# A change to a kernel

A Trainium2 kernel in raw Bass. Each change is traced through the code before it is run; then its result is given, and at the end why.

## The inputs

The reference program's inputs, by name, type and shape:

~~~text
x: float32 [16, 256, 256]
ctx_1024: float32 [16, 256, 256]
L0_attn_Wq: float32 [256, 256]
L0_attn_Wk: float32 [256, 256]
L0_attn_Wv: float32 [256, 256]
L0_attn_Wb: float32 [256, 16]
L0_attn_Wo: float32 [256, 256]
L0_attn_Wfd: float32 [256, 16]
L0_attn_bfd: float32 [16]
L0_attn_Wsd: float32 [256, 16]
L0_attn_bsd: float32 [16]
L0_attn_Wtf1: float32 [16, 8]
L0_attn_btf1: float32 [8]
L0_attn_Wtf2: float32 [8, 1]
L0_attn_btf2: float32 [1]
L0_xattn_wq: float32 [256, 256]
L0_xattn_wk: float32 [256, 256]
L0_xattn_wv: float32 [256, 256]
L0_xattn_wo_w: float32 [256, 256]
L0_xattn_wo_b: float32 [256]
L0_ffn_in_proj_w: float32 [4, 768, 256]
L0_ffn_in_proj_b: float32 [4, 768]
L0_ffn_out_proj_w: float32 [4, 256, 256]
L0_ffn_out_proj_b: float32 [4, 256]
L0_ffn_ln1_w: float32 [4, 256]
L0_ffn_ln1_b: float32 [4, 256]
L0_ffn_lin1_w: float32 [4, 1024, 256]
L0_ffn_lin1_b: float32 [4, 1024]
L0_ffn_lin2_w: float32 [4, 256, 1024]
L0_ffn_lin2_b: float32 [4, 256]
L0_ffn_ln2_w: float32 [4, 256]
L0_ffn_ln2_b: float32 [4, 256]
L0_ffn_gate_w: float32 [4, 256]
L0_ffn_gate_b: float32 [4]
L1_attn_W_qkv: float32 [256, 768]
L1_xattn_igate_kernel: float32 [768, 4]
L1_xattn_igate_bias: float32 [4]
L1_xattn_fgate_kernel: float32 [768, 4]
L1_xattn_fgate_bias: float32 [4]
L1_xattn_outnorm_scale: float32 [256]
L1_ffn_gate_w: float32 [32, 256]
L1_ffn_gate_bias: float32 [32]
L1_ffn_expert_gate: float32 [32, 128, 256]
L1_ffn_expert_up: float32 [32, 128, 256]
L1_ffn_expert_down: float32 [32, 256, 128]
L1_ffn_shared_gate: float32 [256, 256]
L1_ffn_shared_up: float32 [256, 256]
L1_ffn_shared_down: float32 [256, 256]
~~~

## The kernel

This version passes the check below. Parts that the changes do not touch are left out, as marked.

~~~python
from contextlib import ExitStack
import concourse.bass as bass
from concourse import mybir
F32 = mybir.dt.float32
BF16 = mybir.dt.bfloat16
U32 = mybir.dt.uint32
F32R = mybir.dt.float32r
ALU = mybir.AluOpType
ACT = mybir.ActivationFunctionType
AX = mybir.AxisListType
P = 128
BATCH, SEQ, DIM = 16, 256, 256
HEADS, HD = 16, 16
KT = DIM // P
PAIRS = BATCH // 2
TILES = 4
TOK = TILES * P
WINDOW = 64
EXPERTS0, DFF = 4, 1024
FB = DFF // P
EXPERTS1, INNER = 32, 128
ALL_EXPERTS = EXPERTS1 + 2
LN_EPS = 1e-5
MASKED = -1e30
FAR = -3e38
UNITS = 2 * HEADS
QUADS = UNITS // 4
PROBS = 6
BLOCKS = HEADS // 2
class Signal:
    def __init__(self, ctx, nc, name, per, base=0):
        self.sem = ctx.enter_context(nc.semaphore(name))
        self.per = per
        self.base = base
    def __call__(self, it, k):
        return self.sem, it * self.per + (self.base + k)
    def after(self, iterations, per=None):
        later = Signal.__new__(Signal)
        later.sem, later.per, later.base = self.sem, self.per if per is None else per, self.base + iterations * self.per
        return later
def build(nc, d, out):
    with ExitStack() as ctx:
        def sb(name, shape, dt=F32):
            return ctx.enter_context(nc.sbuf_tensor(name, shape, dt))
        def signal(name, per, base=0):
            return Signal(ctx, nc, name, per, base)
        PS = ctx.enter_context(nc.psum_tensor("PS", [P, 8, 512], F32))
        xs = {n: nc.dram_tensor(f"scratch_{n}", (32 * P, DIM), F32).ap() for n in ("x2", "x3", "x5")}
        xsT = {n: nc.dram_tensor(f"scratch_{n}T", (DIM, 32 * P), F32).ap() for n in ("x2", "x3", "x5")}
        route_dram = nc.dram_tensor("scratch_route", (32 * P, ALL_EXPERTS), F32).ap()
        identity = sb("identity", [P, P])
        identity16 = sb("identity16", [P, P], BF16)
        ones = sb("ones", [P, P])
        after = sb("after", [P, P])
# ... lines 55 to 65 left out
        cT = sb("cT", [P, KT, TOK])
        qT = sb("qT", [P, KT, TOK])
        kT = sb("kT", [P, KT, TOK])
        q_high, q_low, k_high, k_low = (sb(n, [P, KT, TOK], F32R) for n in ("q_high", "q_low", "k_high", "k_low"))
        stack_q = sb("stack_q", [P, 2, 4, P], F32R)
        stack_k = sb("stack_k", [P, 2, 4, P], F32R)
        pick_head = sb("pick_head", [P, HEADS, P], F32R)
        V1 = sb("V1", [P, TILES, HEADS, 32])
        prob = sb("prob", [P, PROBS, 2, SEQ])
        neg_max = sb("neg_max", [P, 2, HEADS])
        max_split = sb("max_split", [P, 2, P], F32R)
        maxT = sb("maxT", [P, 2, SEQ], F32R)
        inv_sum = sb("inv_sum", [P, 2, 2, HEADS])
        o = sb("o", [P, TILES, DIM])
# ... lines 80 to 92 left out
        dve_chain = ctx.enter_context(nc.semaphore("dve_chain"))
        pool_chain = ctx.enter_context(nc.semaphore("pool_chain"))
        links = {}
        def link(eng, chain, ins):
            links[eng] = links.get(eng, 0) + 1
            ins.then_inc(chain, 1)
            eng.wait_ge(chain, links[eng])
        def restart(eng, chain):
            eng.sem_clear(chain)
            links[eng] = 0
        def tokens(t):
            return slice(t * P, (t + 1) * P)
        def attention_signals():
            return {k: signal(f"att_{k}", n) for k, n in
                    (("input", 1), ("high", KT), ("low", KT), ("stacked", 2 * BLOCKS), ("q", BLOCKS), ("k", BLOCKS),
                     ("scores", UNITS), ("max", UNITS), ("maxsplit", 2), ("maxturned", 2), ("maxT", 2),
                     ("scoresT", UNITS), ("exp", UNITS), ("pv", QUADS), ("outT", 2), ("outturned", 2), ("normed", 2))}
        def stack_bank(n):
            return 2 + n % 6
        def pe_attention(pe, it, a, mask):
            def stack(g):
                if g % 4 == 0:
                    pe.wait_ge(*a["low"](it, g // 4 + 1))
                for n in (2 * g, 2 * g + 1):
                    if g >= 3:
                        pe.wait_ge(*a[("q", "k")[n % 2]](it, g - 2))
                    high, low, place = ((q_high, q_low, stack_q), (k_high, k_low, stack_k))[n % 2]
                    bank = stack_bank(n)
                    pe.matmul(PS[:, bank, :], place[:, 0, g % 4, :], high[:, g // 4, :], start=True, stop=False)
                    pe.matmul(PS[:, bank, :], place[:, 1, g % 4, :], low[:, g // 4, :], start=False, stop=True)\
                        .then_inc(a["stacked"].sem, 1)
            def scores(n):
                s, h = n // HEADS, n % HEADS
                g, r = h // 2, 64 * (h % 2)
                if n >= 2:
                    pe.wait_ge(*a["max"](it, n - 1))
                if mask is not None:
                    pe.matmul(PS[:, h % 2, :], identity16[:, :], mask[:, :, :], start=True, stop=False)
                for qt in range(2):
                    last = pe.matmul(PS[:, h % 2, qt * SEQ:(qt + 1) * SEQ],
                                     stacked_q[r:r + 64, g, s * SEQ + qt * P:s * SEQ + (qt + 1) * P],
                                     stacked_k[r:r + 64, g, s * SEQ:(s + 1) * SEQ], start=(mask is None),
                                     stop=(mask is None or qt == 1))
                last.then_inc(a["scores"].sem, 1)
            def scores_t(n):
                s, h = n // HEADS, n % HEADS
                g, r = h // 2, 64 * (h % 2)
                bank = 2 + h % 2
                if n >= 2:
                    pe.wait_ge(*a["exp"](it, n - 1))
                if mask is not None:
                    pe.matmul(PS[:, bank, :], identity16[:, :], mask[:, :, :], start=True, stop=False)
                pe.matmul(PS[:, bank, :].rearrange("p (k q) -> p k q", k=2), pick_head[r:r + 64, h, :],
                          maxT[r:r + 64, s, :].unsqueeze(1).to_broadcast([64, 2, SEQ]), start=(mask is None), stop=False)
                for kt in range(2):
                    last = pe.matmul(PS[:, bank, kt * SEQ:(kt + 1) * SEQ],
                                     stacked_k[r:r + 64, g, s * SEQ + kt * P:s * SEQ + (kt + 1) * P],
                                     stacked_q[r:r + 64, g, s * SEQ:(s + 1) * SEQ], start=False, stop=(kt == 1))
                last.then_inc(a["scoresT"].sem, 1)
            def values(quad):
                pe.wait_ge(*a["exp"](it, 4 * quad + 4))
                for kt in range(2):
                    for n in range(4 * quad, 4 * quad + 4):
                        s, h = n // HEADS, n % HEADS
                        last = pe.matmul(PS[32 * (h % 4):32 * (h % 4) + 32, 4 + 2 * s + h // 8,
                                            (h // 4 % 2) * SEQ:(h // 4 % 2 + 1) * SEQ],
                                         V1[:, 2 * s + kt, h, :], prob[:, n % PROBS, kt, :], start=(kt == 0), stop=(kt == 1))
                last.then_inc(a["pv"].sem, 1)
            def turn_max(s):
                pe.wait_ge(*a["maxsplit"](it, s + 1))
                for qt in range(2):
                    last = pe.transpose(PS[:, 4 + 2 * s, qt * P:(qt + 1) * P],
                                        max_split[:, qt, :].bitcast(F32), identity[:, :])
                last.then_inc(a["maxturned"].sem, 1)
            def turn_out(s):
                pe.wait_ge(*a["outT"](it, s + 1))
                for qt in range(2):
                    for g in range(4):
                        last = pe.transpose(PS[:, 4 + 2 * s + qt, g * P:(g + 1) * P],
                                            outT[:, g, qt * P:(qt + 1) * P], identity[:, :])
                last.then_inc(a["outturned"].sem, 1)
            for g in range(BLOCKS + 2):
                if g < BLOCKS:
                    stack(g)
                if g >= 2:
                    pe.wait_ge(*a["k"](it, g - 1))
                    scores(2 * g - 4)
                    scores(2 * g - 3)
            turn_max(0)
            scores(HEADS)
            scores(HEADS + 1)
            pe.wait_ge(*a["maxT"](it, 1))
            for i in range(0, HEADS, 2):
                if i > 0:
                    scores(HEADS + i)
                scores_t(i)
                if i > 0:
                    scores(HEADS + i + 1)
                scores_t(i + 1)
                if i % 4 == 0 and i > 0:
                    values(i // 4 - 1)
            turn_max(1)
            values(QUADS // 2 - 1)
            pe.wait_ge(*a["maxT"](it, 2))
            for i in range(0, HEADS, 2):
                scores_t(HEADS + i)
                scores_t(HEADS + i + 1)
                if i % 4 == 0 and i > 0:
                    values(QUADS // 2 + i // 4 - 1)
                if i == 10:
                    turn_out(0)
            values(QUADS - 1)
            turn_out(1)
        def act_attention(act, it, a):
            act.wait_ge(*a["input"](it, 1))
            for ki in range(KT):
                act.activation(q_high[:, ki, :], qT[:, ki, :], ACT.Copy)
                act.activation(k_high[:, ki, :], kT[:, ki, :], ACT.Copy).then_inc(a["high"].sem, 1)
            for n in range(2 * BLOCKS):
                act.wait_ge(*a["stacked"](it, n + 1))
                dst, done = ((stacked_q, "q"), (stacked_k, "k"))[n % 2]
                act.activation(dst[:, n // 2, :], PS[:, stack_bank(n), :], ACT.Copy).then_inc(a[done].sem, 1)
            for n in range(UNITS):
                act.wait_ge(*a["scoresT"](it, n + 1))
                if n >= PROBS:
                    act.wait_ge(*a["pv"](it, (n - PROBS) // 4 + 1))
                act.activation(prob[:, n % PROBS, :, :].rearrange("p k q -> p (k q)"), PS[:, 2 + n % 2, :], ACT.Exp)\
                    .then_inc(a["exp"].sem, 1)
                if n == HEADS + 6:
                    act.wait_ge(*a["pv"](it, QUADS // 2))
                    act.activation(oT[:, :, :], PS[:, 4:6, :], ACT.Copy)\
                        .then_inc(a["outT"].sem, 1)
            act.wait_ge(*a["pv"](it, QUADS))
            act.wait_ge(*a["outturned"](it, 1))
            act.activation(oT[:, :, :], PS[:, 6:8, :], ACT.Copy)\
                .then_inc(a["outT"].sem, 1)
        def dve_attention(dve, it, a):
            for ki in range(KT):
                dve.wait_ge(*a["high"](it, ki + 1))
                dve.tensor_tensor(q_low[:, ki, :], qT[:, ki, :], q_high[:, ki, :].bitcast(F32), ALU.subtract)
                dve.tensor_tensor(k_low[:, ki, :], kT[:, ki, :], k_high[:, ki, :].bitcast(F32), ALU.subtract)\
                    .then_inc(a["low"].sem, 1)
            for n in range(UNITS):
                s, h = n // HEADS, n % HEADS
                dve.wait_ge(*a["scores"](it, n + 1))
                dve.tensor_reduce(neg_max[:, :, h], PS[:, h % 2, :].rearrange("p (q k) -> p q k", q=2),
                                  AX.X, ALU.max, negate=True).then_inc(a["max"].sem, 1)
                if h == HEADS - 1:
                    dve.wait_ge(*a["max"](it, n + 1))
                    split = max_split[:, :, :].rearrange("p q (w r) -> p q w r", w=2)
                    twice = neg_max[:, :, :].unsqueeze(2).to_broadcast([P, 2, 2, HEADS])
                    link(dve, dve_chain, dve.tensor_copy(split[:, :, :, 0:HEADS], twice))
                    dve.tensor_tensor(split[:, :, :, HEADS:32], twice, split[:, :, :, 0:HEADS].bitcast(F32), ALU.subtract)\
                        .then_inc(a["maxsplit"].sem, 1)
                    dve.wait_ge(*a["maxturned"](it, s + 1))
                    dve.tensor_copy(maxT[:, s, :], PS[:, 4 + 2 * s, 0:SEQ]).then_inc(a["maxT"].sem, 1)
            for s in range(2):
                dve.wait_ge(*a["outturned"](it, s + 1))
                heads = PS[:, 4 + 2 * s:6 + 2 * s, :].rearrange("p q (h e) -> p q h e", e=32)
                link(dve, dve_chain, dve.reciprocal(inv_sum[:, s, :, :], heads[:, :, :, HD]))
                dve.tensor_tensor(o[:, 2 * s:2 * s + 2, :].rearrange("p q (h e) -> p q h e", e=HD), heads[:, :, :, 0:HD],
                                  inv_sum[:, s, :, :].unsqueeze(3).to_broadcast([P, 2, HEADS, HD]), ALU.mult)\
                    .then_inc(a["normed"].sem, 1)
        def pe_turn(pe, src, bank, tiles=TILES):
            for t in range(tiles):
                for ki in range(KT):
                    last = pe.transpose(PS[:, bank + t // 2, ((t % 2) * 2 + ki) * P:((t % 2) * 2 + ki + 1) * P],
                                        src[:, t, ki * P:(ki + 1) * P], identity[:, :])
            return last
        def act_turned(act, dst, bank, tiles=TILES):
            for b in range(tiles // 2):
                last = act.activation(
                    dst[:, :, 2 * b * P:(2 * b + 2) * P].rearrange("p k (t j) -> p t k j", t=2),
                    PS[:, bank + b, :].rearrange("p (t k j) -> p t k j", t=2, k=2), ACT.Copy)
            return last
        def dve_stats(dve, src, ready, tiles=TILES):
            for t in range(tiles):
                ins = dve.bn_stats(stats[:, t, :], src[:, t, :])
            link(dve, dve_chain, ins)
            for t in range(tiles):
                ins = dve.bn_aggr(mv[:, t, :], stats[:, t, :])
            link(dve, dve_chain, ins)
            dve.tensor_scalar(var_eps[:, 0:tiles], mv[:, 0:tiles, 1], LN_EPS, None, ALU.add).then_inc(ready.sem, 1)
        def dve_normalise(dve, dst, src, tiles=TILES):
            for t in range(tiles):
                ins = dve.tensor_scalar(dst[:, t, :], src[:, t, :], mv[:, t, 0:1], rstd[:, t:t + 1],
                                        ALU.subtract, ALU.mult)
            return ins
        def pool_rstd(pool, it, var_ready, rstd_ready, k=1, tiles=TILES):
            pool.wait_ge(*var_ready(it, k))
            pool.tensor_tensor(rstd[:, 0:tiles], var_eps[:, 0:tiles], minus_half[:, 0:tiles], ALU.pow).then_inc(rstd_ready.sem, 1)
        attention_buffers, phase1_buffers, phase2_buffers = ExitStack(), ExitStack(), ExitStack()
        stacked_q, stacked_k = (attention_buffers.enter_context(nc.sbuf_tensor(n, [P, BLOCKS, TOK], F32R))
                                for n in ("stacked_q", "stacked_k"))
        attention_buffers.close()
        STACKED = 2 * BLOCKS * TOK
        sb1 = lambda name, shape, dt=F32: phase1_buffers.enter_context(nc.sbuf_tensor(name, shape, dt))
        big = sb1("big", [P, TILES, 512])
        kw = big[:, :, :].rearrange("p t (f d) -> p t f d", f=2)
        qk = sb1("qk", [P, TILES, 512])
# ... lines 293 to 345 left out
        mask_stage = [big[:, n, :].rearrange("p (t k) -> p t k", t=2) for n in range(2)]
        stack_stage = [qkT[:, 2 * n:2 * n + 2, :].rearrange("p n (g r) -> p n g r", g=4) for n in range(2)]
        X1_WEIGHTS = [(wqk, "wqk"), (wvg, "wvg"), (wo, "wo"), (xwq, "xwq"), (xwk, "xwk"), (xwv, "xwv"), (xwo, "xwo"),
                      (wtf1, "wtf1"), (wtf2, "wtf2"), (gate0, "gate0"), (gate0_bias, "gate0_bias"),
                      (decay_bias, "decay_bias"), (btf1, "btf1"), (btf2, "btf2"), (wo_b, "wo_b"),
                      (cosT, "cosT"), (sinT, "sinT"), (stack_stage[0], "stack_q"), (stack_stage[1], "stack_k"),
                      (qk, "pick_head"),
                      (block_diag, "block_diag"), (identity, "identity"),
                      (after, "after"), (upto, "upto"), (mask_stage[0], "window_mask"), (mask_stage[1], "causal_mask")]
        WEIGHTS1 = 16 * len(X1_WEIGHTS)
        def rows(ap, it, n):
            return ap[bass.ds(it * (n * P), n * P), :].rearrange("(t p) f -> p t f", p=P)
        def columns(ap, it, n):
            return ap[:, bass.ds(it * n * P, n * P)].rearrange("(k p) t -> p k t", p=P)
        def sp_load1(sp, it):
            sp.dma_start(xT[:, :, :], columns(d["xT"], it, TILES)).then_inc(in1.sem, 16)
            sp.dma_start(cT[:, :, :], columns(d["ctxT"], it, TILES)).then_inc(in1.sem, 16)
            sp.dma_start(x[:, :, :], rows(d["x"], it, TILES)).then_inc(in1.sem, 16)
        def sp_store1(sp, it):
            sp.wait_ge(*one["x2"](it, 1))
            sp.dma_start(rows(xs["x2"], it, TILES), y[:, :, :]).then_inc(stored1.sem, 16)
            sp.wait_ge(*one["x2T"](it, 1))
            sp.dma_start(columns(xsT["x2"], it, TILES), yT[:, :, :]).then_inc(stored1.sem, 16)
        def sp_phase1(sp):
            sp.sem_inc(stored1.sem, 32)
            for dst, name in X1_WEIGHTS:
                sp.dma_start(dst[tuple(slice(None) for _ in dst.shape)], d[name]).then_inc(weights_loaded.sem, 16)
            sp_load1(sp, 0)
            with sp.Fori(0, PAIRS - 1) as it:
                sp.wait_ge(*one["x1"](it, 1))
                sp.wait_ge(*one["kv"](it, 1))
                sp_load1(sp, it + 1)
                sp_store1(sp, it)
            sp_store1(sp, PAIRS - 1)
            sp.wait_ge(*stored1(PAIRS - 1, 32))
# ... lines 381 to 535 left out
        def dve_phase1(dve):
            dve.wait_ge(weights_loaded.sem, WEIGHTS1)
            link(dve, dve_chain, dve.memset(V1[:, :, :, :], 0.0))
            dve.memset(V1[:, :, :, HD:HD + 1], 1.0)
            for n, dst in enumerate((stack_q, stack_k)):
                dve.tensor_copy(dst[:, :, :, :], stack_stage[n])
            dve.tensor_copy(pick_head[:, :, :].rearrange("p h k -> p (h k)"),
                            qk[:, :, :].rearrange("p t f -> p (t f)"))
            dve.memset(max_split[:, :, :].bitcast(F32), 0.0)
            dve.memset(logits8[:, :, :], FAR)
            dve.tensor_scalar(nbtf1[:, :], btf1[:, :], -1.0, None, ALU.mult)
            link(dve, dve_chain, dve.tensor_scalar(nbtf2[:, :], btf2[:, :], -1.0, None, ALU.mult))
            dve.memset(eps6[:, :], 1e-6)
            dve.tensor_copy(window_mask[:, :, :], mask_stage[0])
            dve.tensor_copy(causal_mask[:, :, :], mask_stage[1])
            dve.tensor_copy(identity16[:, :], identity[:, :])
            dve.memset(mean_col[:, :], 1.0 / SEQ)
            dve.memset(minus_half[:, :], -0.5)
            dve.memset(ones[:, :], 1.0).then_inc(consts_ready.sem, 1)
            dve.wait_ge(*consts_ready(0, 1))
            with dve.Fori(0, PAIRS) as it:
                restart(dve, dve_chain)
                heads = lambda ap: ap.rearrange("p t (h e) -> p t h e", e=HD)
                spread = lambda ap: ap.unsqueeze(3).to_broadcast([P, TILES, HEADS, HD])
                dve.wait_ge(*one["qkvg"](it, 1))
                dve.tensor_tensor(gate_sb[:, :, :], PS[:, 4:8, DIM:DIM + 48],
                                  decay_bias[:, :].unsqueeze(1).to_broadcast([P, TILES, 48]),
                                  ALU.add).then_inc(one["gz"].sem, 1)
                dve.wait_ge(*one["sq"](it, 1))
                link(dve, dve_chain, dve.tensor_reduce(sumsq[:, :], big[:, :, :].rearrange("p t (h e) -> p (t h) e", e=HD),
                                                       AX.X, ALU.add))
                dve.tensor_scalar(sumsq[:, :], sumsq[:, :], 1e-24, None, ALU.max).then_inc(one["sumsq"].sem, 1)
                dve.wait_ge(*one["gexp"](it, 1))
                link(dve, dve_chain, dve.tensor_scalar(gate_exp[:, :, :], gate_exp[:, :, :], 1.0, None, ALU.add))
# ... lines 570 to 573 left out
                link(dve, dve_chain, dve.tensor_tensor(
                    qk[:, :, :].rearrange("p t (h e) -> p (t h) e", e=HD),
                    PS[:, 0:4, :].rearrange("p t (h e) -> p (t h) e", e=HD),
                    inv_norm[:, :].unsqueeze(2).to_broadcast([P, P, HD]), ALU.mult))
# ... lines 578 to 620 left out
                def rope(pa, pb, scale, dst):
                    for sign, first, second, blk in ((ALU.subtract, cosT, sinT, 0), (ALU.add, sinT, cosT, 1)):
                        dve.scalar_tensor_tensor(out=rope_a[:, :], in0=pa, scalar=scale, in1=first[:, :],
                                                 op0=ALU.mult, op1=ALU.mult)
                        link(dve, dve_chain, dve.scalar_tensor_tensor(out=rope_b[:, :], in0=pb, scalar=scale,
                                                                      in1=second[:, :], op0=ALU.mult, op1=ALU.mult))
                        link(dve, dve_chain, dve.tensor_tensor(dst[:, blk, :], rope_a[:, :], rope_b[:, :], sign))
# ... lines 628 to 669 left out
        def pool_phase1(pool):
            pool.wait_ge(weights_loaded.sem, WEIGHTS1)
            pool.wait_ge(*consts_ready(0, 1))
            with pool.Fori(0, PAIRS) as it:
                pool.wait_ge(*one["sumsq"](it, 1))
                pool.tensor_tensor(inv_norm[:, :], sumsq[:, :], minus_half[:, :], ALU.pow).then_inc(one["rnorm"].sem, 1)
                pool_rstd(pool, it, one["var"], one["rstd"])
                pool.wait_ge(*one["x1"](it, 1))
                pool.tensor_tensor(xb[:, :, :], xn[:, :, :], wo_b[:, :].unsqueeze(1).to_broadcast([P, TILES, DIM]),
                                   ALU.add).then_inc(one["x1b"].sem, 1)
                pool_rstd(pool, it, one["var"], one["rstd"], 2)
        phase1_buffers.close()
        ctx.enter_context(phase2_buffers)
        sb2 = lambda name, shape, dt=F32: phase2_buffers.enter_context(nc.sbuf_tensor(name, shape, dt))
        hT = sb2("hT", [P, 2, FB, SEQ])
        sb2("under_stacked2", [P, STACKED - 2 * FB * SEQ])
        W_QKV, W_OUT, W_UP, W_DOWN = 2 * 768 + DIM + 4, 2 * DIM + 3 * DIM, KT * DFF + FB, FB * DIM + 3 * DIM
# ... lines 687 to 700 left out
        PIECES = (("qkv", w_qkv, "f_qkv"), ("out", w_out, "f_out"), ("up", w_up, "f_up"), ("down", w_down, "f_down"))
        def sp_piece(sp, it, expert, n):
            name, dst, src = PIECES[n]
            for e in range(2):
                sp.dma_start(dst[:, e, :], d[src][bass.ds(expert[e], 1), :, :].rearrange("a p n -> p (a n)"))\
                    .then_inc(loaded2[name].sem, 16)
        def sp_experts(sp, it):
            return [sp.value_load(expert_index[0:1, bass.ds(it * 2 + e, 1)], min_val=0, max_val=EXPERTS0 - 1)
                    for e in range(2)]
        def sp_store2(sp, it):
            sp.wait_ge(*two["x3"](it, 1))
            sp.dma_start(rows(xs["x3"], it, 2), y[:, 0:2, :]).then_inc(stored2.sem, 16)
            sp.wait_ge(*two["x3T"](it, 1))
            sp.dma_start(columns(xsT["x3"], it, 2), yT[:, :, 0:SEQ]).then_inc(stored2.sem, 16)
# ... lines 715 to 825 left out
                def scale_shift(w, start):
                    for e in range(2):
                        last = dve.tensor_tensor(halves(xn, e), halves(xn, e), row(w, e, start), ALU.mult)
                    link(dve, dve_chain, last)
                    for e in range(2):
                        last = dve.tensor_tensor(halves(xn, e), halves(xn, e), row(w, e, start + DIM), ALU.add)
                    return last
# ... lines 833 to 890 left out
        sb3 = lambda name, shape, dt=F32: phase3_buffers.enter_context(nc.sbuf_tensor(name, shape, dt))
        NH, DH = 4, 64
        SLOT_HEADS = (0, 2, 1, 3)
        GROUPS = 4
# ... lines 895 to 917 left out
        CT = sb3("CT", [P, 2, NH, SEQ])
# ... lines 919 to 946 left out
        def sp_load3(sp, it):
            sp.dma_start(xT[:, :, :], columns(xsT["x3"], it, TILES)).then_inc(in3.sem, 16)
            sp.dma_start(x[:, :, :], rows(xs["x3"], it, TILES)).then_inc(in3.sem, 16)
            sp.dma_start(cT[:, :, :], columns(d["ctxT"], it, TILES)).then_inc(in3.sem, 16)
            sp.dma_start(c[:, :, :], rows(d["ctx"], it, TILES)).then_inc(in3.sem, 16)
        def sp_store3(sp, it):
            sp.wait_ge(*three["x5"](it, 1))
            sp.dma_start(rows(xs["x5"], it, TILES), y[:, :, :]).then_inc(stored3.sem, 16)
            sp.wait_ge(*three["x5T"](it, 1))
            sp.dma_start(columns(xsT["x5"], it, TILES), yT[:, :, :]).then_inc(stored3.sem, 16)
            sp.wait_ge(*three["route"](it, 1))
            sp.dma_start(rows(route_dram, it, TILES), route[:, :, :]).then_inc(stored3.sem, 16)
        def sp_phase3(sp):
            for dst, name in W3:
                sp.dma_start(dst[tuple(slice(None) for _ in dst.shape)], d[name]).then_inc(weights_loaded.sem, 16)
            sp_load3(sp, 0)
            with sp.Fori(0, PAIRS - 1) as it:
                sp.wait_ge(*three["h"](it, 4))
                sp_load3(sp, it + 1)
                sp_store3(sp, it)
            sp_store3(sp, PAIRS - 1)
            sp.wait_ge(*stored3(PAIRS - 1, 48))
        def width(t):
            return (t % 2 + 1) * P
        def pe_phase3(pe):
            pe.wait_ge(weights_loaded.sem, WEIGHTS1 + 16 * len(W3))
            with pe.Fori(0, PAIRS) as it:
# ... lines 974 to 984 left out
                for t in range(TILES):
                    s, w = t // 2, width(t)
                    pe.matmul(PS[:, t, 0:w], identity16[:, :], causal_mask[:, t % 2, 0:w], start=True, stop=False)
                    for ki in range(KT):
                        last = pe.matmul(PS[:, t, 0:w], qT[:, ki, tokens(t)], kT[:, ki, s * SEQ:s * SEQ + w],
                                         start=False, stop=(ki == 1))
                    last.then_inc(three["scores"].sem, 1)
                pe.wait_ge(*three["v"](it, 1))
                for s in range(2):
# ... lines 994 to 1071 left out
        def act_phase3(act):
            with act.Fori(0, PAIRS) as it:
# ... lines 1074 to 1076 left out
                for t in range(TILES):
                    act.wait_ge(*three["max"](it, t + 1))
                    act.activation(aprob[:, t, 0:width(t)], PS[:, t, 0:width(t)], ACT.Exp, bias=neg_max3[:, t:t + 1],
                                   accum_out=row_sum[:, t:t + 1]).then_inc(three["exp"].sem, 1)
# ... lines 1081 to 1091 left out
                def mix_exp(t):
                    act.wait_ge(*three["run"](it, t + 1))
                    if t >= 2:
                        act.wait_ge(*three["C"](it, t - 1))
                    for slot, h in enumerate(SLOT_HEADS):
                        src = PS[:, 4 * (t % 2) + slot // 2, (slot % 2) * SEQ:(slot % 2) * SEQ + width(t)]
                        last = act.activation(Dm[:, t % 2, slot, 0:width(t)], src, ACT.Exp, bias=neg_run[:, t, h:h + 1])
                    last.then_inc(three["D"].sem, 1)
# ... lines 1100 to 1118 left out
        def dve_phase3(dve):
# ... lines 1120 to 1124 left out
            with dve.Fori(0, PAIRS) as it:
                restart(dve, dve_chain)
                def chained(ins):
                    link(dve, dve_chain, ins)
# ... lines 1129 to 1131 left out
                for t in range(TILES):
                    dve.wait_ge(*three["scores"](it, t + 1))
                    dve.tensor_reduce(neg_max3[:, t:t + 1], PS[:, t, 0:width(t)], AX.X, ALU.max, negate=True)\
                        .then_inc(three["max"].sem, 1)
                dve.wait_ge(*three["exp"](it, 4))
                chained(dve.reciprocal(row_sum[:, :], row_sum[:, :]))
# ... lines 1138 to 1150 left out
                dve.scalar_tensor_tensor(out=abs_f[:, :, :], in0=forget, scalar=-1.0, in1=forget,
                                         op0=ALU.mult, op1=ALU.max).then_inc(three["abs"].sem, 1)
                chained(dve.tensor_scalar(min_f[:, :, :], forget, 0.0, None, ALU.min))
                dve.wait_ge(*three["flog"](it, 1))
# ... lines 1155 to 1161 left out
                def mix_max(t):
                    dve.wait_ge(*three["ab"](it, t + 1))
                    base = 4 * (t % 2)
                    src = PS[:, base:base + 2, :].rearrange("p b (h k) -> p b h k", h=2)[:, :, :, 0:width(t)]
                    dve.tensor_reduce(by_slot(neg_run[:, t, :]), src, AX.X, ALU.max, negate=True).then_inc(three["run"].sem, 1)
                def mix_c(t):
                    dve.wait_ge(*three["D"](it, t + 1))
                    if t >= 2:
                        dve.wait_ge(*three["Cturned"](it, t - 1))
                    base = 4 * (t % 2) + 2
                    src = PS[:, base:base + 2, :].rearrange("p b (h k) -> p (b h) k", h=2)[:, :, 0:width(t)]
                    dst = Cm[:, t % 2, :, 0:width(t)]
                    dve.scalar_tensor_tensor(out=dst, in0=src, scalar=float(DH) ** -0.5, in1=Dm[:, t % 2, :, 0:width(t)],
                                             op0=ALU.mult, op1=ALU.mult).then_inc(three["C"].sem, 1)
                    dve.wait_ge(*three["C"](it, t + 1))
                    chained(dve.tensor_reduce(by_slot(row_C[:, t, :]), dst.rearrange("p (b h) k -> p b h k", b=2),
                                              AX.X, ALU.add))
# ... lines 1179 to 1200 left out
                chained(dve.tensor_scalar(hmean[:, :], hmean[:, :], 1.0 / DH, None, ALU.mult))
                dve.tensor_tensor(per_head, per_head, spread(hmean[:, :]), ALU.subtract).then_inc(three["hc"].sem, 1)
                dve.wait_ge(*three["hsq"](it, 1))
                chained(dve.tensor_reduce(hvar[:, :], hsq[:, :, :].rearrange("p t (h e) -> p (t h) e", h=NH), AX.X, ALU.add))
# ... lines 1205 to 1253 left out
        def pool_phase3(pool):
            with pool.Fori(0, PAIRS) as it:
                pool_rstd(pool, it, three["var"], three["rstd"], 1)
                pool.wait_ge(*three["hvar"](it, 1))
                pool.tensor_tensor(hvar[:, :], hvar[:, :], minus_half[:, 0:TILES * NH], ALU.pow)\
                    .then_inc(three["hrstd"].sem, 1)
                pool_rstd(pool, it, three["var"], three["rstd"], 2)
        phase3_buffers.close()
        sb4 = lambda name, shape, dt=F32: ctx.enter_context(nc.sbuf_tensor(name, shape, dt))
        NT = BATCH * SEQ // P
        NG = NT // TILES
        W_EXPERT = 2 * KT * INNER + DIM
# ... lines 1266 to 1273 left out
        STEPS = 2 * NG
# ... lines 1275 to 1300 left out
                def up(n):
                    j, g = n // NG, n % NG
                    if g == 0:
                        pe.wait_ge(*expert_loaded[j](it, 16))
                    pe.wait_ge(*four["hidden"](it, n - 1))
                    for m in range(2):
                        for ki in range(KT):
                            col = (ki * 2 + m) * INNER
                            last = pe.matmul(PS[:, 2 * (n % 2) + m, :], w_expert[:, j, col:col + INNER],
                                             xT4[:, ki, g * TOK:(g + 1) * TOK], start=(ki == 0), stop=(ki == 1))
                    last.then_inc(four["gu"].sem, 1)
                def down(n):
                    j = n // NG
                    pe.wait_ge(*four["hidden"](it, n + 1))
                    pe.wait_ge(*four["added"](it, n - 1))
                    for t in range(TILES):
                        last = pe.matmul(PS[:, 4 + 2 * (n % 2) + t // 2, (t % 2) * DIM:(t % 2 + 1) * DIM],
                                         hT4[:, n % 2, tokens(t)], w_expert[:, j, 2 * KT * INNER:],
                                         start=True, stop=True)
                    last.then_inc(four["down"].sem, 1)
# ... lines 1321 to 1325 left out
        def act_phase4(act):
            with act.Fori(0, ALL_EXPERTS // 2) as it:
                for n in range(STEPS):
                    act.wait_ge(*four["gu"](it, n + 1))
                    act.wait_ge(*four["hidden"](it, n - 1))
                    act.activation(silu_g[:, n % 2, :], PS[:, 2 * (n % 2), :], ACT.Silu).then_inc(four["silu"].sem, 1)
# ... lines 1332 to 1336 left out
                def hidden(n):
                    dve.wait_ge(*four["silu"](it, n + 1))
                    if n >= 2:
                        dve.wait_ge(*four["down"](it, n - 1))
                    dve.tensor_tensor(hT4[:, n % 2, :], silu_g[:, n % 2, :], PS[:, 2 * (n % 2) + 1, :], ALU.mult)\
                        .then_inc(four["hidden"].sem, 1)
                def add(n):
                    j, g = n // NG, n % NG
                    dve.wait_ge(*four["down"](it, n + 1))
                    for t in range(TILES):
                        tile = TILES * g + t
                        last = dve.scalar_tensor_tensor(
                            out=acc[:, tile, :], in0=PS[:, 4 + 2 * (n % 2) + t // 2, (t % 2) * DIM:(t % 2 + 1) * DIM],
                            scalar=route4[:, tile, bass.ds(it * 2 + j, 1)], in1=acc[:, tile, :],
                            op0=ALU.mult, op1=ALU.add)
                    last.then_inc(four["added"].sem, 1)
# ... lines 1353 to 1366 left out
        def pool_phase4(pool):
            with pool.Fori(0, NG) as g:
                pool_rstd(pool, g, four_ln["var"], four_ln["rstd"])
        block = ctx.enter_context(nc.Block())
        @block.sync
        def _(sp):
            sp_phase1(sp)
            sp_phase2(sp)
            sp_phase3(sp)
            sp_phase4(sp)
        @block.tensor
        def _(pe):
            pe_phase1(pe)
            pe_phase2(pe)
            pe_phase3(pe)
            pe_phase4(pe)
        @block.scalar
        def _(act):
            act_phase1(act)
            act_phase2(act)
            act_phase3(act)
            act_phase4(act)
        @block.vector
        def _(dve):
            dve_phase1(dve)
            dve_phase2(dve)
            dve_phase3(dve)
            dve_phase4(dve)
        @block.gpsimd
        def _(pool):
            pool_phase1(pool)
            pool_phase2(pool)
            pool_phase3(pool)
            pool_phase4(pool)
def more_layout(f, h, np):
    E = "L0_ffn_"
# ... lines 1403 to 1416 left out
    M = "L1_xattn_"
# ... lines 1418 to 1422 left out
    F = "L1_ffn_"
# ... lines 1424 to 1430 left out
def _rows(w, rows=128):
    import numpy as np
    return np.ascontiguousarray(w.reshape(w.shape[0] // rows, rows, w.shape[1]).transpose(1, 0, 2))
def _spread(v):
    import numpy as np
    return np.ascontiguousarray(np.broadcast_to(np.asarray(v).reshape(1, -1), (128, np.asarray(v).size)))
def _column(v):
    import numpy as np
    return np.ascontiguousarray(np.asarray(v).reshape(-1, 128).T)
def layout(a):
    import numpy as np
    f = {k: np.asarray(v) for k, v in a.items()}
    P = 128
# ... lines 1444 to 1448 left out
    L = "L0_attn_"
    h["wqk"] = _rows(np.concatenate([f[L + "Wq"], f[L + "Wk"]], 1))
    h["wvg"] = _rows(np.concatenate([f[L + "Wv"], f[L + "Wb"], f[L + "Wfd"], f[L + "Wsd"]], 1))
    h["decay_bias"] = _spread(np.concatenate([np.zeros(16, np.float32), f[L + "bfd"], f[L + "bsd"]]))
    h["wo"] = _rows(f[L + "Wo"])
    w1 = np.zeros((P, KT, P), np.float32)
    w2 = np.zeros((P, HEADS), np.float32)
    for n in range(HEADS):
        w1[16 * (n % 8):16 * (n % 8) + 16, n // 8, 8 * n:8 * n + 8] = f[L + "Wtf1"]
        w2[8 * n:8 * n + 8, n:n + 1] = f[L + "Wtf2"]
    h["wtf1"], h["wtf2"] = w1, w2
    h["btf1"] = np.ascontiguousarray(np.tile(f[L + "btf1"], HEADS).reshape(P, 1))
    h["btf2"] = _spread(f[L + "btf2"])
    X = "L0_xattn_"
# ... lines 1463 to 1465 left out
    h["gate0"] = _rows(f["L0_ffn_gate_w"].T)
    h["gate0_bias"] = f["L0_ffn_gate_b"].reshape(1, -1)
    half = DIM // 2
    inv_freq = (1.0 / np.float32(10000.0) ** (np.arange(half, dtype=np.float32) / half)).astype(np.float32)
    angle = (np.arange(SEQ, dtype=np.float32)[:, None] * inv_freq[None, :]).astype(np.float32).T
    h["cosT"] = np.ascontiguousarray(np.tile(np.cos(angle), (1, 2)).astype(np.float32))
    h["sinT"] = np.ascontiguousarray(np.tile(np.sin(angle), (1, 2)).astype(np.float32))
    row = np.arange(P)
    for name, halves in (("stack_q", (0, 1, 0)), ("stack_k", (0, 0, 1))):
        place = np.zeros((P, 2, 4, P), np.float32)
        for g in range(4):
            for j in range(2):
                for n, part in enumerate(halves):
                    for e in range(HD):
                        place[32 * g + HD * j + e, part, g, 64 * j + HD * n + e] = 1.0
        h[name] = place
    pick = np.zeros((P, HEADS, P), np.float32)
    for n in range(HEADS):
        pick[64 * (n % 2) + n, n] = pick[64 * (n % 2) + HEADS + n, n] = 1.0
    h["pick_head"] = pick.reshape(P, TILES, 2 * DIM)
    h["block_diag"] = (row[:, None] // HD == row[None, :] // HD).astype(np.float32)
    heads = np.zeros((4, 4, P), np.float32)
    for n in range(4):
        heads[n, n, :] = 1.0
    h["head_rows"] = heads
    h["identity"] = np.eye(P, dtype=np.float32)
    h["after"] = (row[:, None] > row[None, :]).astype(np.float32)
    h["upto"] = (row[:, None] <= row[None, :]).astype(np.float32)
    q = (np.arange(2)[:, None] * P + row[None, :])[:, :, None]
    k = np.arange(SEQ)[None, None, :]
    window = np.where(np.abs(k - q) <= WINDOW, 0.0, MASKED)
    causal = np.where(k <= q, 0.0, MASKED)
    for n, m in (("window_mask", window), ("causal_mask", causal)):
        h[n] = np.ascontiguousarray(m.transpose(1, 0, 2).astype(np.float32))
    more_layout(f, h, np)
    return h
def kernel(**inputs):
    import numpy as np
# ... lines 1504 to 1506 left out
    arrays = {n: np.ascontiguousarray(v) for n, v in layout(inputs).items()}
    nc = bacc.Bacc("TRN2", target_bir_lowering=False, num_devices=1)
    d = {n: nc.dram_tensor(f"in_{n}", v.shape, mb.dt.from_np(v.dtype), kind="ExternalInput").ap()
         for n, v in arrays.items()}
    out = nc.dram_tensor("out", (BATCH * SEQ, DIM), F32, kind="ExternalOutput").ap()
    build(nc, d, out)
    r = run_bass_kernel_spmd(nc, [{f"in_{n}": v for n, v in arrays.items()}], core_ids=[0])
    return r.results[0]["out"].reshape(BATCH, SEQ, DIM)
~~~

## The check

Each version is built for the chip and then run in the instruction-level simulator with its race detector on. The run must end, and the outputs must be finite and agree with the reference within bounds. A version can fail by a data race, a semaphore race, a deadlock, NaN or inf, wrong values, a read of memory that it has not written, or a refusal by the build. The simulator fills memory that was never written with NaN and refuses most reads of bytes that still belong to an earlier tile.

## Change 1, to the kernel above

~~~diff
--- before.py
+++ after.py
@@ -25,6 +25,9 @@
 FAR = -3e38
 UNITS = 2 * HEADS
 QUADS = UNITS // 4
+BATCH_UNITS = 8
+BATCHES = UNITS // BATCH_UNITS
+LAG = 12
 PROBS = 6
 BLOCKS = HEADS // 2
 class Signal:
@@ -69,7 +72,7 @@
         q_high, q_low, k_high, k_low = (sb(n, [P, KT, TOK], F32R) for n in ("q_high", "q_low", "k_high", "k_low"))
         stack_q = sb("stack_q", [P, 2, 4, P], F32R)
         stack_k = sb("stack_k", [P, 2, 4, P], F32R)
-        pick_head = sb("pick_head", [P, HEADS, P], F32R)
+        pick_head = sb("pick_head", [P, BATCH_UNITS, P], F32R)
         V1 = sb("V1", [P, TILES, HEADS, 32])
         prob = sb("prob", [P, PROBS, 2, SEQ])
         neg_max = sb("neg_max", [P, 2, HEADS])
@@ -105,17 +108,17 @@
         def attention_signals():
             return {k: signal(f"att_{k}", n) for k, n in
                     (("input", 1), ("high", KT), ("low", KT), ("stacked", 2 * BLOCKS), ("q", BLOCKS), ("k", BLOCKS),
-                     ("scores", UNITS), ("max", UNITS), ("maxsplit", 2), ("maxturned", 2), ("maxT", 2),
+                     ("scores", UNITS), ("max", UNITS), ("maxsplit", BATCHES), ("maxturned", BATCHES), ("maxT", BATCHES),
                      ("scoresT", UNITS), ("exp", UNITS), ("pv", QUADS), ("outT", 2), ("outturned", 2), ("normed", 2))}
         def stack_bank(n):
-            return 2 + n % 6
+            return 2 + (n + 4) % 5
         def pe_attention(pe, it, a, mask):
             def stack(g):
                 if g % 4 == 0:
                     pe.wait_ge(*a["low"](it, g // 4 + 1))
                 for n in (2 * g, 2 * g + 1):
-                    if g >= 3:
-                        pe.wait_ge(*a[("q", "k")[n % 2]](it, g - 2))
+                    if n >= 5:
+                        pe.wait_ge(*a[("q", "k")[(n - 5) % 2]](it, (n - 5) // 2 + 1))
                     high, low, place = ((q_high, q_low, stack_q), (k_high, k_low, stack_k))[n % 2]
                     bank = stack_bank(n)
                     pe.matmul(PS[:, bank, :], place[:, 0, g % 4, :], high[:, g // 4, :], start=True, stop=False)
@@ -137,13 +140,13 @@
             def scores_t(n):
                 s, h = n // HEADS, n % HEADS
                 g, r = h // 2, 64 * (h % 2)
-                bank = 2 + h % 2
+                bank, slot = 2 + h % 2, n // BATCH_UNITS % 2
                 if n >= 2:
                     pe.wait_ge(*a["exp"](it, n - 1))
                 if mask is not None:
                     pe.matmul(PS[:, bank, :], identity16[:, :], mask[:, :, :], start=True, stop=False)
-                pe.matmul(PS[:, bank, :].rearrange("p (k q) -> p k q", k=2), pick_head[r:r + 64, h, :],
-                          maxT[r:r + 64, s, :].unsqueeze(1).to_broadcast([64, 2, SEQ]), start=(mask is None), stop=False)
+                pe.matmul(PS[:, bank, :].rearrange("p (k q) -> p k q", k=2), pick_head[r:r + 64, n % BATCH_UNITS, :],
+                          maxT[r:r + 64, slot, :].unsqueeze(1).to_broadcast([64, 2, SEQ]), start=(mask is None), stop=False)
                 for kt in range(2):
                     last = pe.matmul(PS[:, bank, kt * SEQ:(kt + 1) * SEQ],
                                      stacked_k[r:r + 64, g, s * SEQ + kt * P:s * SEQ + (kt + 1) * P],
@@ -158,11 +161,10 @@
                                             (h // 4 % 2) * SEQ:(h // 4 % 2 + 1) * SEQ],
                                          V1[:, 2 * s + kt, h, :], prob[:, n % PROBS, kt, :], start=(kt == 0), stop=(kt == 1))
                 last.then_inc(a["pv"].sem, 1)
-            def turn_max(s):
-                pe.wait_ge(*a["maxsplit"](it, s + 1))
+            def turn_max(b):
+                pe.wait_ge(*a["maxsplit"](it, b + 1))
                 for qt in range(2):
-                    last = pe.transpose(PS[:, 4 + 2 * s, qt * P:(qt + 1) * P],
-                                        max_split[:, qt, :].bitcast(F32), identity[:, :])
+                    last = pe.transpose(PS[:, 7, qt * P:(qt + 1) * P], max_split[:, qt, :].bitcast(F32), identity[:, :])
                 last.then_inc(a["maxturned"].sem, 1)
             def turn_out(s):
                 pe.wait_ge(*a["outT"](it, s + 1))
@@ -171,36 +173,26 @@
                         last = pe.transpose(PS[:, 4 + 2 * s + qt, g * P:(g + 1) * P],
                                             outT[:, g, qt * P:(qt + 1) * P], identity[:, :])
                 last.then_inc(a["outturned"].sem, 1)
-            for g in range(BLOCKS + 2):
-                if g < BLOCKS:
-                    stack(g)
-                if g >= 2:
-                    pe.wait_ge(*a["k"](it, g - 1))
-                    scores(2 * g - 4)
-                    scores(2 * g - 3)
-            turn_max(0)
-            scores(HEADS)
-            scores(HEADS + 1)
-            pe.wait_ge(*a["maxT"](it, 1))
-            for i in range(0, HEADS, 2):
-                if i > 0:
-                    scores(HEADS + i)
-                scores_t(i)
-                if i > 0:
-                    scores(HEADS + i + 1)
-                scores_t(i + 1)
-                if i % 4 == 0 and i > 0:
-                    values(i // 4 - 1)
-            turn_max(1)
-            values(QUADS // 2 - 1)
-            pe.wait_ge(*a["maxT"](it, 2))
-            for i in range(0, HEADS, 2):
-                scores_t(HEADS + i)
-                scores_t(HEADS + i + 1)
-                if i % 4 == 0 and i > 0:
-                    values(QUADS // 2 + i // 4 - 1)
-                if i == 10:
-                    turn_out(0)
+            stack(0)
+            stack(1)
+            for n in range(UNITS + LAG):
+                if n % 2 == 0 and n // 2 + 2 < BLOCKS:
+                    stack(n // 2 + 2)
+                if n % 2 == 0 and n // 2 < BLOCKS:
+                    pe.wait_ge(*a["k"](it, n // 2 + 1))
+                if n < UNITS:
+                    scores(n)
+                if n % BATCH_UNITS == 1 and n > 1:
+                    turn_max(n // BATCH_UNITS - 1)
+                t = n - LAG
+                if t >= 0:
+                    if t % BATCH_UNITS == 0:
+                        pe.wait_ge(*a["maxT"](it, t // BATCH_UNITS + 1))
+                    scores_t(t)
+                    if t >= 5 and t % 4 == 1:
+                        values(t // 4 - 1)
+                    if t == HEADS + 6:
+                        turn_out(0)
             values(QUADS - 1)
             turn_out(1)
         def act_attention(act, it, a):
@@ -232,20 +224,28 @@
                 dve.tensor_tensor(q_low[:, ki, :], qT[:, ki, :], q_high[:, ki, :].bitcast(F32), ALU.subtract)
                 dve.tensor_tensor(k_low[:, ki, :], kT[:, ki, :], k_high[:, ki, :].bitcast(F32), ALU.subtract)\
                     .then_inc(a["low"].sem, 1)
+            def copy_max(b):
+                dve.wait_ge(*a["maxturned"](it, b + 1))
+                if b >= 2:
+                    dve.wait_ge(*a["scoresT"](it, (b - 1) * BATCH_UNITS))
+                dve.tensor_copy(maxT[:, b % 2, :], PS[:, 7, 0:SEQ]).then_inc(a["maxT"].sem, 1)
             for n in range(UNITS):
-                s, h = n // HEADS, n % HEADS
+                h = n % HEADS
                 dve.wait_ge(*a["scores"](it, n + 1))
                 dve.tensor_reduce(neg_max[:, :, h], PS[:, h % 2, :].rearrange("p (q k) -> p q k", q=2),
                                   AX.X, ALU.max, negate=True).then_inc(a["max"].sem, 1)
-                if h == HEADS - 1:
+                b = n // BATCH_UNITS
+                if n % BATCH_UNITS == BATCH_UNITS - 1:
                     dve.wait_ge(*a["max"](it, n + 1))
                     split = max_split[:, :, :].rearrange("p q (w r) -> p q w r", w=2)
-                    twice = neg_max[:, :, :].unsqueeze(2).to_broadcast([P, 2, 2, HEADS])
-                    link(dve, dve_chain, dve.tensor_copy(split[:, :, :, 0:HEADS], twice))
-                    dve.tensor_tensor(split[:, :, :, HEADS:32], twice, split[:, :, :, 0:HEADS].bitcast(F32), ALU.subtract)\
+                    twice = neg_max[:, :, h + 1 - BATCH_UNITS:h + 1].unsqueeze(2).to_broadcast([P, 2, 2, BATCH_UNITS])
+                    high = split[:, :, :, 0:BATCH_UNITS]
+                    link(dve, dve_chain, dve.tensor_copy(high, twice))
+                    dve.tensor_tensor(split[:, :, :, BATCH_UNITS:2 * BATCH_UNITS], twice, high.bitcast(F32), ALU.subtract)\
                         .then_inc(a["maxsplit"].sem, 1)
-                    dve.wait_ge(*a["maxturned"](it, s + 1))
-                    dve.tensor_copy(maxT[:, s, :], PS[:, 4 + 2 * s, 0:SEQ]).then_inc(a["maxT"].sem, 1)
+                if n % BATCH_UNITS == 1 and b > 0:
+                    copy_max(b - 1)
+            copy_max(BATCHES - 1)
             for s in range(2):
                 dve.wait_ge(*a["outturned"](it, s + 1))
                 heads = PS[:, 4 + 2 * s:6 + 2 * s, :].rearrange("p q (h e) -> p q h e", e=32)
@@ -349,7 +349,7 @@
                       (wtf1, "wtf1"), (wtf2, "wtf2"), (gate0, "gate0"), (gate0_bias, "gate0_bias"),
                       (decay_bias, "decay_bias"), (btf1, "btf1"), (btf2, "btf2"), (wo_b, "wo_b"),
                       (cosT, "cosT"), (sinT, "sinT"), (stack_stage[0], "stack_q"), (stack_stage[1], "stack_k"),
-                      (qk, "pick_head"),
+                      (qk[:, 0:2, :], "pick_head"),
                       (block_diag, "block_diag"), (identity, "identity"),
                       (after, "after"), (upto, "upto"), (mask_stage[0], "window_mask"), (mask_stage[1], "causal_mask")]
         WEIGHTS1 = 16 * len(X1_WEIGHTS)
@@ -540,7 +540,7 @@
             for n, dst in enumerate((stack_q, stack_k)):
                 dve.tensor_copy(dst[:, :, :, :], stack_stage[n])
             dve.tensor_copy(pick_head[:, :, :].rearrange("p h k -> p (h k)"),
-                            qk[:, :, :].rearrange("p t f -> p (t f)"))
+                            qk[:, 0:2, :].rearrange("p t f -> p (t f)"))
             dve.memset(max_split[:, :, :].bitcast(F32), 0.0)
             dve.memset(logits8[:, :, :], FAR)
             dve.tensor_scalar(nbtf1[:, :], btf1[:, :], -1.0, None, ALU.mult)
@@ -1479,10 +1479,10 @@
                     for e in range(HD):
                         place[32 * g + HD * j + e, part, g, 64 * j + HD * n + e] = 1.0
         h[name] = place
-    pick = np.zeros((P, HEADS, P), np.float32)
-    for n in range(HEADS):
-        pick[64 * (n % 2) + n, n] = pick[64 * (n % 2) + HEADS + n, n] = 1.0
-    h["pick_head"] = pick.reshape(P, TILES, 2 * DIM)
+    pick = np.zeros((P, BATCH_UNITS, P), np.float32)
+    for n in range(BATCH_UNITS):
+        pick[64 * (n % 2) + n, n] = pick[64 * (n % 2) + BATCH_UNITS + n, n] = 1.0
+    h["pick_head"] = pick.reshape(P, 2, 2 * DIM)
     h["block_diag"] = (row[:, None] // HD == row[None, :] // HD).astype(np.float32)
     heads = np.zeros((4, 4, P), np.float32)
     for n in range(4):
~~~

### Trace

1. The diff, hunk by hunk.
 - Constants: `BATCH_UNITS = 8`, `BATCHES = 4`, `LAG = 12`.
 - `pick_head` shrinks to [P, 8, P].
 - `maxsplit`, `maxturned` and `maxT` become 4 per iteration.
 - `stack_bank` uses banks 2 to 6, and the wait in `stack` moves from three blocks back to five places back.
 - `scores_t` indexes `pick_head` by `n % 8` and `maxT` by `n // 8 % 2`.
 - `turn_max(b)` always writes bank 7.
 - The PE order becomes one loop of 44 trips, with `scores_t` 12 units behind `scores`.
 - DVE splits the maxima every 8 units, and `copy_max` runs two units later.
 - The `pick_head` staging uses `qk[:, 0:2, :]`, and the host array matches it.

2. Stack banks. `2 + (n + 4) % 5` gives n=0→6, 1→2, 2→3, 3→4, 4→5, 5→6, and at the end 11→2, 12→3, 13→4, 14→5, 15→6. Does the reuse wait name the right copy? For n=5 it waits for "q" at 1, which is the copy of n=0. For n=6 it waits for "k" at 1, the copy of n=1. For n=15 it waits for "q" at 6, the copy of n=10. Each is exactly the former user of that bank.

3. Does bank 6 being first, or bank 7 being left for later, lose an order against the code before attention? That code is left out. The old `stack(0)` to `stack(2)` wrote banks 2 to 7 with only the `low` wait before them, so every one of these banks already had to be free at that wait. The new writes follow the same `low` wait, and bank 7 is written later still.

4. Stacks against scores on PE. At n=0 the queue has stack(0), stack(1), stack(2), then `k` ≥ 1 and scores(0). stack(2) waits for `q` ≥ 1, which ACT gives after stacked 1. stack(7) is issued at n=10, and `k` ≥ 8 is waited for at n=14. ACT copies all 16 stacks before its first exp, and every stack is issued before scores_t(0) at n=12, so no circular wait arises here.

5. Can scores_t meet an unread stack bank? scores_t(0) at n=12 writes bank 2, last held by stack n=11, the sixth `k`. PE has just waited for `k` ≥ 7. scores_t(1) at n=13 writes bank 3, held by n=12, a `q` copy that ACT issued before the seventh `k` copy. The Trainium skill's PSUM page describes ScalarE's queue as strict FIFO, so the seventh `k` follows that read. From t=2 on, `exp(it, n - 1)` guards each bank.

6. The maxima in time. DVE at n=7 waits for `max` ≥ 8, splits and raises `maxsplit` to 1. PE at n=9 issues scores(9) and then turn_max(0). DVE at n=9 needs scores 10, reduces, then waits for `maxturned` 1 and copies. Could PE and DVE block each other? scores(9) needs `max` ≥ 8 only, and turn_max(0) needs the split, which lies before DVE's n=8. Both proceed. The middle trip behaves alike: split at 15, turn at 17, copy at 17. In the last, the split is at 31, turn_max(3) at PE n=33, and `copy_max(3)` after the DVE loop.

7. Is `maxT` ready in time? PE waits for it at t=0, 8, 16 and 24, that is n=12, 20, 28 and 36. The matching turns are at n=9, 17, 25 and 33, all earlier in the queue, and the DVE reduces before each copy need scores 10, 18, 26 and 32, also earlier. `copy_max(2)` waits for scoresT 8, which is t=7 at n=19, ahead of the turn at n=25. `copy_max(3)` waits for 16, which is n=27. There is no cycle. Those same waits protect the two `maxT` slots from being overwritten while batches 0 and 1 still read them. In a next iteration, DVE has passed `outturned` 2, which PE raises after all scores_t.

8. Can turn_max overwrite bank 7 before DVE has copied it? turn_max(1) at n=17 follows PE's `maxT` ≥ 1 at n=12; turn_max(2) at 25 follows `maxT` ≥ 2 at 20; turn_max(3) at 33 follows `maxT` ≥ 3 at 28. `max_split` itself is rewritten at DVE n=15, after `maxturned` 1 was met at n=9, and likewise at 23 and 31. The first split of the next iteration follows `copy_max(3)`.

9. Bank 7 also receives values: `4 + 2 * s + h // 8` is 7 for quads 6 and 7. values(6) is issued at t=29, n=41, after `maxT` ≥ 4 at n=36. The copy out of bank 7 has therefore completed. Quads 0 to 5 go to banks 4, 5 and 6, whose last stacks, n=13, 14 and 15, are covered by `k` ≥ 8 and, before the values, by `exp` waits that come after every ACT stack copy.

10. The `prob` ring. values run at t=5, 9, 13, ..., 29 for quads 0 to 6, and quad 7 comes after the loop. exp(6) needs `pv` 1; values(0) needs exp 4 and sits after scores_t(5), itself needing exp 4. exp(10) needs `pv` 2 from t=9. exp(26) needs `pv` 6 from t=25, and exp(30) needs 7 from t=29. Each is issued before the scores_t of that exp.

11. turn_out(0) moves to t=22. It waits for `outT` 1, which ACT gives after exp(22) and `pv` 4. exp(22) needs scoresT 23, issued just before, and `pv` 5 from t=21. values(3) came at t=17. PE is held while ACT reads banks 4 and 5, so no PE write meets that read. The second `oT` copy still waits for `outturned` 1. How `outT` names `oT` is in the left-out lines, but the diff leaves it alone.

12. Values of the maxima. `split` has r=64; high parts go to columns 0 to 7 and low parts to 8 to 15 of each half. After the transpose these are partitions 64w+j and 64w+8+j. `pick` sets 64(n%2)+n and that plus 8, with n=0..7, and `scores_t` reads rows from `64 * (h % 2)`; the parity of h equals that of n%8. Do stale columns 16 to 63 hold NaN? The memset of `max_split` zeroes them, and nothing writes them later. `neg_max[:, :, h + 1 - 8:h + 1]` gives 0:8 at h=7 and 8:16 at h=15. Later reduces of the same columns (n=16, n=24) come after `maxturned` 1 and 2, so the split has finished reading.

13. Shapes. `pick_head` is 8·128 = 1024 per partition; `qk[:, 0:2, :]` is 2·512 = 1024; the host reshape (P, 2, 512) agrees. `dst.shape` works on this view as it does for the existing `stack_stage` views. DVE reads bank 7 as its sole PSUM input, and each transpose writes 128 columns within one bank. `s` is gone from the DVE unit loop, but nothing there still uses it.

14. Semaphore totals. Every trip raises the three resized signals 4 times, and `per` is 4, also carried by `after`. The DVE chain has four linked copies instead of two, each waited for at once. No unmatched count appears.

15. Weighing. The riskiest new access is bank 7, shared by four transposes, four DVE copies and the last two quads. `pe.wait_ge(*a["maxT"](it, t // BATCH_UNITS + 1))` orders the later transposes and the quads behind the copies, and the `maxturned` wait in `copy_max` orders each copy behind its transposes. No fault follows from the printed lines; the remaining risk lies in left-out users of the banks and signals. The version should pass.

Verdict before the run: it passes the check (chance of passing: 91 in 100).

### Result

The version deadlocked.

~~~text
DeadlockException: Deadlock detected!
simulate(): machine quiescent with 43 timeline(s) still parked — deadlock:
  core 0 I-1074: parked on SemWait { wait: SyncWait { sync_type: semaphore, id: 162, ant_name: Some("att_maxsplit"), wait_mode: sem_ge_reg, wait_value: None, wait_reg: Some("PE_tmp_1071") }, receive_overhead_ns: 29 }
  core 0 I-2535: parked on SemWait { wait: SyncWait { sync_type: semaphore, id: 165, ant_name: Some("att_scoresT"), wait_mode: sem_ge_reg, wait_value: None, wait_reg: Some("Activation_tmp_2532") }, receive_overhead_ns: 4 }
  core 0 I-3362: parked on SemWait { wait: SyncWait { sync_type: semaphore, id: 169, ant_name: Some("att_outturned"), wait_mode: sem_ge_reg, wait_value: None, wait_reg: Some("DVE_tmp_3186") }, receive_overhead_ns: 7 }
[cut]
~~~

## Trying a fix

In the printed part of the cut message, PE waits on `att_maxsplit`, ACT on `att_scoresT`, DVE on `att_outturned`. The new PE loop runs n = 0 to 43, and `if n % BATCH_UNITS == 1 and n > 1:` holds at 9, 17, 25, 33 and also 41. That last trip calls `turn_max(4)`, which waits for a fifth `maxsplit`; DVE raises four per iteration. `scores_t(29)` stands behind it, so ACT lacks `scoresT` 30. DVE is past `copy_max(3)`; `turn_out(0)` ran at n = 34, so it lacks `outturned` 2, which `turn_out(1)` gives after the loop. Steps 6 and 14 counted four turns. The repair must end the turns at b = 3. A fifth split would be wrong, since no fifth batch exists. The DVE condition stops at n = 25 and is sound.

~~~diff
--- before.py
+++ after.py
@@ -183,5 +183,5 @@
                 if n < UNITS:
                     scores(n)
-                if n % BATCH_UNITS == 1 and n > 1:
+                if n % BATCH_UNITS == 1 and 1 < n <= UNITS + 1:
                     turn_max(n // BATCH_UNITS - 1)
                 t = n - LAG
~~~

With the bound at 33, `turn_max` runs at n = 9, 17, 25 and 33, matching four splits and four copies. At n = 41 PE goes on to `scores_t(29)` and `values(6)`, and both `outturned` counts arrive. No semaphore or space total changes. Bank 7 is then written by `values(6)` only after `maxT` 4. The code behind n = 41 and the later iterations have not run yet, so a hidden fault in a left-out bank user is the remaining risk. Chance of passing: 90 in 100.

The patched version passed the check.

The run confirms the patch: without the call at n = 41 every wait is met and the outputs agree, so the left-out users of the banks that the forecast feared raise no fault in the simulator; the patched version was not run on a chip. The patch cures the fault. It gives up no overlap and no part of the change, and no other printed place needs the bound. Against the try's "No semaphore or space total changes", one count in the program does change: the `maxturned` increments written per iteration fall from five to four, which is what its `per` allows.

## Why change 1 failed

A wait for at least a count can be met only if the increments that can happen without that wait having passed reach the count. The wait in question is `pe.wait_ge(*a["maxsplit"](it, b + 1))`. DVE's next `maxsplit` after the fourth lies behind its wait for `outturned` 2, which PE raises only past this wait. Before the change, `turn_max(0)` and `turn_max(1)` were written out, against a `maxsplit` of 2. A chip would hang too: the Trainium skill's page on hangs names an unsatisfiable semaphore wait as a usual cause.

The trace in hindsight. Step 6 missed the fault: "In the last, the split is at 31, turn_max(3) at PE n=33" holds for the fourth batch, but that turn is not the last call. The step took four calls because there are four batches and did not run the condition over the 44 trips that step 1 had counted. Step 7 repeated the list 9, 17, 25, 33, and step 8 also stopped at 33.

Step 14's "No unmatched count appears" is false, and so is its claim that each of the three resized signals is raised 4 times: a fifth `turn_max` call, once past its wait, would raise `maxturned` again. Step 15's "No fault follows from the printed lines" is false for the same reason. Its "four transposes" on bank 7 is false too: `turn_max` issues two transposes per call and is called five times, and `turn_out(1)` also writes that bank.

Step 9 even stood in the trip n=41 for `values(6)`, yet did not test the `turn_max` line above it. The lag makes the loop run 12 trips past the last unit, and 41 % 8 = 1. That is enough to show the call, and `BATCHES = 4` shows that it has no partner.

To carry over. When calls are folded into one loop, evaluate each condition over the whole range, drain trips included, and compare the highest count that its waits ask for with the increments that can happen without those waits having passed.
